# A change to a kernel

A Trainium2 kernel in Tile for eight cores. Each change is traced through the code before it is run; then its result is given, and at the end why.

## The inputs

From the reference program:

~~~python
kernel_name = 'mk_flamingo_gated_d1_seqx_r4_95759a'
_drawn_inputs = setup_float32
def setup_float32(seed: int=0):
    np.random.seed(seed)
    _w = jnp.asarray
    def _rec_inputs():
        import jax
        import jax.numpy as jnp
        _rk = jax.random.key(0)
        x = 7.22e-05 + 1 * jax.random.normal(jax.random.fold_in(_rk, 1), (16, 128, 512), jnp.float32)
        _lenS = 128 - jax.random.randint(jax.random.fold_in(_rk, 7), (16,), 0, max(1, 128 // 4) + 1, jnp.int32)
        _lenS2 = 128 - jax.random.randint(jax.random.fold_in(_rk, 8), (16,), 0, max(1, 128 // 4) + 1, jnp.int32)
        _ctx_2048P = jax.random.normal(jax.random.fold_in(_rk, 11), (16, 16, 512), jnp.float32)
        _ctx_2048c = jax.random.dirichlet(jax.random.fold_in(_rk, 511), 0.3 * jnp.ones((16,), jnp.float32), (16, 128))
        _ctx_2048t = jnp.einsum('bsk,bkd->bsd', _ctx_2048c, _ctx_2048P)
        _ctx_2048t = _ctx_2048t * jax.lax.rsqrt(jnp.mean(jnp.square(_ctx_2048t)) + 1e-12) * 0.953939
        ctx_2048 = 4.13588e-05 + 0.999923 * (_ctx_2048t + 0.3 * jax.random.normal(jax.random.fold_in(_rk, 611), (16, 128, 512), jnp.float32))
        _g = jax.random.normal(jax.random.fold_in(_rk, 9001), (2, 1), jnp.float32)
        _g = jnp.sign(_g) * jnp.maximum(jnp.abs(_g), 1.0) + (_g == 0) * 1.0
        g_xattn = _g[0]
        g_ffn = _g[1]
        return (x, ctx_2048, g_xattn, g_ffn)
    x, ctx_2048, g_xattn, g_ffn = _rec_inputs()
    def _L0_xattn_setup():
        import jax, jax.numpy as jnp
        import numpy as np
        N_HEAD = 8
        key = jax.random.key(0)
        k1, k2, k3 = jax.random.split(key, 3)
        b, d, m = (4, 256, 512)
        c, n = (256, 512)
        q = jax.random.normal(k1, (b, d, m), dtype=jnp.float32)
        k = jax.random.normal(k2, (d // d * b, d, n), dtype=jnp.float32).reshape(b, d, n)
        v = jax.random.normal(k3, (b, c, n), dtype=jnp.float32)
        return {'q': q, 'k': k, 'v': v}
    _L0_xattn_all = _L0_xattn_setup()
    _L0_xattn_in = {k: v for k, v in _L0_xattn_all.items() if k in ()}
    del _L0_xattn_all
    def _L0_ffn_setup():
        import jax, jax.numpy as jnp
        import numpy as np
        B, S, H, E = (4, 512, 512, 8)
        key = jax.random.key(0)
        k_x, k_wg, k_w, k_b = jax.random.split(key, 4)
        x = jax.random.normal(k_x, (B, S, H), dtype=jnp.float32)
        wg = jax.random.normal(k_wg, (H, E), dtype=jnp.float32) * (1.0 / np.sqrt(H))
        W = jax.random.normal(k_w, (E, H, H), dtype=jnp.float32) * (1.0 / np.sqrt(H))
        b = jax.random.normal(k_b, (E, H), dtype=jnp.float32) * 0.01
        return {'x': x, 'wg': wg, 'W': W, 'b': b}
    _L0_ffn_all = _L0_ffn_setup()
    _L0_ffn_in = {k: v for k, v in _L0_ffn_all.items() if k in ('wg', 'W', 'b')}
    del _L0_ffn_all
    return {'x': x, 'ctx_2048': ctx_2048, 'g_xattn': g_xattn, 'g_ffn': g_ffn, 'L0_ffn_wg': _L0_ffn_in['wg'], 'L0_ffn_W': _L0_ffn_in['W'], 'L0_ffn_b': _L0_ffn_in['b']}
def setup_float32(seed=0):
    import zlib
    import numpy as np
    out = dict(_drawn_inputs(seed))
    spreads = {}
    factors = {'L0_ffn_b': 8.0}
    for name, (base, spread) in spreads.items():
        noise = np.random.default_rng([zlib.crc32(name.encode()), seed]).standard_normal(out[name].shape)
        drawn = base * np.exp(spread * noise) if base else spread * noise
        out[name] = jnp.asarray(drawn.astype(out[name].dtype))
    for name, factor in factors.items():
        out[name] = (out[name] * factor).astype(out[name].dtype)
    return out
def setup_inputs():
    return {k: jnp.asarray(v).astype(jnp.bfloat16) for k, v in setup_float32(0).items()}
~~~

## The kernel

This version passes the check below.

~~~python
import concourse.bass as bass
from concourse import mybir
from concourse.masks import make_identity
ALU = mybir.AluOpType
ACTF = mybir.ActivationFunctionType
AX = mybir.AxisListType
BF = mybir.dt.bfloat16
F32 = mybir.dt.float32
U32 = mybir.dt.uint32
GROUPS = [list(range(8))]
SHARD = ("core_a", "core_b", "hbm")
def input_shard_spec():
    return {
        "x": (SHARD, None, None),
        "ctx_2048": (SHARD, None, None),
        "L0_ffn_W": (SHARD, None, None),
    }
def kernel(tc, ins, outs):
    nc = tc.nc
    x, ctx = ins["x"], ins["ctx_2048"]
    W, wg, bias = ins["L0_ffn_W"], ins["L0_ffn_wg"], ins["L0_ffn_b"]
    gx, gf = ins["g_xattn"], ins["g_ffn"]
    out = outs[0]
    V, G, S, T = nc.vector, nc.gpsimd, nc.scalar, nc.tensor
    with (
        tc.sbuf_pool(name="const", bufs=1) as cp,
        tc.sbuf_pool(name="work", bufs=2) as wp,
        tc.sbuf_pool(name="probs", bufs=3) as pp,
        tc.psum_pool(name="ps_s3", bufs=1) as ps3,
        tc.psum_pool(name="ps_s2", bufs=1) as ps2,
        tc.psum_pool(name="ps_a", bufs=1) as psa,
        tc.psum_pool(name="ps_o", bufs=1) as pso,
        tc.psum_pool(name="ps_x", bufs=1) as psx,
    ):
        x0 = [cp.tile([128, 512], BF, name=f"x0{b}") for b in range(2)]
        kk = [cp.tile([128, 512], BF, name=f"kk{b}") for b in range(2)]
        wsb = cp.tile([128, 4, 512], BF, name="wsb")
        wgs = cp.tile([128, 4, 8], BF, name="wgs")
        bsb = cp.tile([40, 512], BF, name="bsb")
        th_in = cp.tile([128, 2], BF, name="th_in")
        th = cp.tile([128, 2], F32, name="th")
        nc.sync.dma_start(out=x0[0][:], in_=x[0])
        S.dma_start(out=kk[0][:], in_=ctx[0])
        nc.sync.dma_start(out=wsb[:], in_=W[0].rearrange("(c p) h -> p c h", p=128))
        S.dma_start(out=x0[1][:], in_=x[1])
        S.dma_start(out=kk[1][:], in_=ctx[1])
        nc.sync.dma_start(out=wgs[:], in_=wg.rearrange("(c p) e -> p c e", p=128))
        nc.sync.dma_start(out=bsb[32:40, :], in_=bias[:, :])
        nc.sync.dma_start(out=th_in[:, 0:1], in_=gx[None, :].to_broadcast([128, 1]))
        xT = [cp.tile([128, 4, 128], BF, name=f"xT{b}") for b in range(2)]
        vT = [cp.tile([128, 4, 8, 17], BF, name=f"vT{b}") for b in range(2)]
        qh = [[cp.tile([128, 512], BF, name=f"qh{b}{p}") for p in range(2)] for b in range(2)]
        dummy = cp.tile([128, 1], F32, name="dummy")
        pidx = cp.tile([128, 1], mybir.dt.int32, name="pidx")
        par_i = cp.tile([128, 1], mybir.dt.int32, name="par_i")
        mpar = cp.tile([128, 2], F32, name="mpar")
        nhalf = cp.tile([128, 1], F32, name="nhalf")
        ident = cp.tile([128, 128], BF, name="ident")
        avg = cp.tile([128, 128], BF, name="avg")
        sel = cp.tile([8, 8, 128], BF, name="sel")
        iota8 = cp.tile([128, 8], F32, name="iota8")
        def consts():
            V.memset(dummy[:], 0.0)
            S.activation(dummy[:], dummy[:], ACTF.Exp)
            G.iota(pidx[:], pattern=[[0, 1]], base=0, channel_multiplier=1)
            G.memset(nhalf[:], -0.5)
            make_identity(nc, ident[:])
            for b in range(2):
                V.memset(vT[b][:, :, :, 16:17], 1.0)
            V.memset(avg[:], 1.0 / 512)
            V.tensor_scalar(par_i[:], pidx[:], 4, 1, ALU.logical_shift_right, ALU.bitwise_and)
            V.tensor_copy(mpar[:, 1:2], par_i[:])
            V.tensor_scalar(mpar[:, 0:1], mpar[:, 1:2], -1.0, 1.0, ALU.mult, ALU.add)
        def consts2():
            G.dma_start(out=th_in[:, 1:2], in_=gf[None, :].to_broadcast([128, 1]))
            G.iota(
                iota8[:], pattern=[[1, 8]], base=0, channel_multiplier=0, allow_small_or_imprecise_dtypes=True
            )
            G.memset(sel[:], 0.0)
            G.affine_select(
                out=sel[:], in_=sel[:], pattern=[[-1, 8], [0, 128]], compare_op=ALU.not_equal,
                fill=1.0, base=0, channel_multiplier=1,
            )
        def rstd_of(dst, var_ap, n):
            ve = wp.tile([128, 1], F32, name="ve")
            V.tensor_scalar(ve[:n], var_ap, 1e-5, None, ALU.add)
            G.tensor_tensor(dst, ve[:n], nhalf[:n], ALU.pow)
        stat = {}
        def prep(b):
            st = wp.tile([128, 6], F32, name="bnst")
            V.bn_stats(st[:], x0[b][:])
            ag = cp.tile([128, 2], F32, name=f"bnag{b}")
            V.bn_aggr(ag[:], st[:])
            rs = wp.tile([128, 1], F32, name="rs")
            rstd_of(rs[:], ag[:, 1:2], 128)
            rm = cp.tile([128, 2], F32, name=f"rm{b}")
            V.tensor_scalar(rm[:], mpar[:], rs[:], None, ALU.mult)
            stat[b] = (ag, rm)
        def prep_q(b, p):
            ag, rm = stat[b]
            V.tensor_scalar(qh[b][p][:], x0[b][:], ag[:, 0:1], rm[:, p : p + 1], ALU.subtract, ALU.mult)
        def tr_v(b):
            tv = psx.tile([128, 4, 128], BF, name="xx")
            for c in range(4):
                T.transpose(tv[:, c], kk[b][:, c * 128 : (c + 1) * 128], ident[:])
            V.tensor_copy(vT[b][:, :, :, 0:16], tv[:].rearrange("p c (h r) -> p c h r", h=8))
        def tr_x(b):
            tx = psx.tile([128, 4, 128], BF, name="xx")
            for c in range(4):
                T.transpose(tx[:, c], x0[b][:, c * 128 : (c + 1) * 128], ident[:])
            V.tensor_copy(xT[b][:], tx[:])
        wT = cp.tile([128, 4, 512], BF, name="wT")
        wall = cp.tile([128, 8, 2048], BF, name="wall")
        def w_tr(c):
            tw = psx.tile([128, 512], BF, name="xx")
            for o in range(4):
                T.transpose(tw[:, o * 128 : (o + 1) * 128], wsb[:, o, c * 128 : (c + 1) * 128], ident[:])
            V.tensor_copy(wT[:, c], tw[:])
        def w_gather():
            with tc.collective(replica_groups=GROUPS, shared_outs=[wall[:]], sems=1) as cc:
                inc = cc.remote_dma_broadcast_einops(
                    wall[:], wT[:].rearrange("p c o -> p (c o)"), remote_sem=cc.sems[0], repeat="R p f -> S p R f"
                )
                cc.wait_inc(cc.sems[0], inc, acquire=[wall[:]])
        items = [(2 * b + p, c, j) for b in range(2) for p in range(2) for c in range(4) for j in range(4)]
        units, i = [], 0
        while i < 64:
            n = 3 if len(units) % 2 == 0 else 2
            units.append(items[i : i + n])
            i += n
        acc = {}
        def qk_exp(u):
            its = units[u]
            n = 3 if u % 2 == 0 else 2
            sp = (ps3 if u % 2 == 0 else ps2).tile([128, n, 512], F32, name=f"s{n}")
            for k, (g, c, j) in enumerate(its):
                b, p = g // 2, g % 2
                T.matmul(
                    sp[:, k], lhsT=kk[b][32 * j : 32 * j + 32, c * 128 : (c + 1) * 128],
                    rhs=qh[b][p][32 * j : 32 * j + 32, :], start=True, stop=True,
                )
            pr = pp.tile([128, n, 512], BF, name=f"p{n}")
            S.activation(pr[:, : len(its)], sp[:, : len(its)], ACTF.Exp, scale=0.25)
            return pr
        def pv(pr, k, g, c, j):
            b, p = g // 2, g % 2
            if c == 0 and j == 0:
                acc[g] = psa.tile([128, 4, 4, 17], F32, name="acc")
            for mc in range(4):
                T.matmul(
                    acc[g][:, mc, j], lhsT=pr[:, k, mc * 128 : (mc + 1) * 128], rhs=vT[b][:, c, 2 * j + p],
                    start=(c == 0 and j == 0 and mc == 0), stop=(c == 3 and j == 3 and mc == 3),
                    skip_group_check=True,
                )
        def act_tiles(nm, dt):
            return [cp.tile([128, 4, 128], dt, name=f"{nm}{b}") for b in range(2)]
        x1T, x1b = act_tiles("x1T", F32), act_tiles("x1b", BF)
        xh, xl, sq = act_tiles("xh", BF), act_tiles("xl", BF), act_tiles("sq", BF)
        def part(t, p):
            return t[:].rearrange("p a (j q r) -> p q a j r", j=4, q=2)[:, p]
        def post_attn(g):
            b, p = g // 2, g % 2
            a = acc[g]
            rec = wp.tile([128, 4, 4], F32, name="rec")
            V.reciprocal(rec[:], a[:, :, :, 16])
            at = wp.tile([128, 4, 4, 16], F32, name="at")
            V.scalar_tensor_tensor(
                at[:].rearrange("p a j r -> p (a j) r"), a[:, :, :, 0:16].rearrange("p a j r -> p (a j) r"),
                th[:, 0:1], rec[:].rearrange("p a j -> p (a j)").unsqueeze(2).to_broadcast([128, 16, 16]),
                ALU.mult, ALU.mult,
            )
            V.tensor_tensor(part(x1T[b], p), at[:], part(xT[b], p), ALU.add)
            V.tensor_copy(part(x1b[b], p), part(x1T[b], p))
        def center(g):
            b, p = g // 2, g % 2
            m = psx.tile([128, 4, 16], F32, name="xx")
            for mc in range(4):
                T.matmul(m[:], lhsT=avg[:], rhs=part(x1b[b], p)[:, mc], start=mc == 0, stop=mc == 3)
            xc = wp.tile([128, 4, 4, 16], F32, name="xc")
            V.tensor_tensor(xc[:], part(x1T[b], p), m[:].unsqueeze(1).to_broadcast([128, 4, 4, 16]), ALU.subtract)
            V.tensor_copy(part(xh[b], p), xc[:])
            V.tensor_tensor(part(xl[b], p), xc[:], part(xh[b], p), ALU.subtract)
            V.tensor_tensor(part(sq[b], p), part(xh[b], p), part(xh[b], p), ALU.mult)
        def ffn(b):
            n = 128
            tail = b == 1
            center(2 * b + 1)
            yield 150, 1700, False
            lg = psx.tile([n, 9], F32, name="xx")
            for mc in range(4):
                T.matmul(lg[:, 0:8], lhsT=xh[b][:, mc], rhs=wgs[:, mc], start=mc == 0, stop=False, skip_group_check=True)
                T.matmul(lg[:, 0:8], lhsT=xl[b][:, mc], rhs=wgs[:, mc], start=False, stop=False, skip_group_check=True)
            for mc in range(4):
                T.matmul(lg[:, 8:9], lhsT=sq[b][:, mc], rhs=avg[:, 0:1], start=False, stop=mc == 3, skip_group_check=True)
            rs = wp.tile([n, 1], F32, name="rs2")
            rstd_of(rs[:], lg[:, 8:9], n)
            ls = wp.tile([n, 8], F32, name="ls")
            V.tensor_copy(ls[:], lg[:, 0:8])
            mx = wp.tile([n, 8], F32, name="mx")
            V.max(mx[:], ls[:])
            mi = wp.tile([n, 8], U32, name="mi")
            V.max_index(mi[:], mx[:], ls[:])
            mif = wp.tile([n, 1], F32, name="mif")
            V.tensor_copy(mif[:], mi[:, 0:1])
            nm = wp.tile([n, 1], F32, name="nm")
            V.tensor_scalar(nm[:], mx[:, 0:1], rs[:], -1.0, ALU.mult, ALU.mult)
            ex = wp.tile([n, 8], F32, name="ex")
            sm = wp.tile([n, 1], F32, name="sm")
            S.activation(ex[:], ls[:], ACTF.Exp, bias=nm[:], scale=rs[:], accum_out=sm[:])
            gt = wp.tile([n, 1], F32, name="gt")
            V.reciprocal(gt[:], sm[:])
            V.tensor_tensor(gt[:], gt[:], th[:n, 1:2], ALU.mult)
            cc = wp.tile([n, 40], BF, name="cc")
            V.memset(cc[:], 0.0)
            V.tensor_scalar(cc[:, 32:40], iota8[:n], mif[:], gt[:], ALU.is_equal, ALU.mult)
            V.tensor_scalar(cc[:, 0:8], cc[:, 32:40], rs[:], None, ALU.mult)
            yield 350, 2500, False
            ct = psx.tile([40, n], BF, name="xx")
            T.transpose(ct[:], cc[:], ident[:n, :n])
            cs = wp.tile([40, n], BF, name="cs")
            V.tensor_copy(cs[:], ct[:])
            yield 80, 400, False
            xm = wp.tile([128, 8, 4, n], BF, name="xm")
            for h in range(2):
                mp = psx.tile([128, 4, n], F32, name="xx")
                for e in range(4):
                    T.matmul(mp[:, e], lhsT=sel[:, h * 4 + e], rhs=cs[0:8], start=True, stop=True)
                ms = wp.tile([128, 4, n], BF, name="ms")
                if tail:
                    S.copy(ms[:], mp[:])
                else:
                    V.tensor_copy(ms[:], mp[:])
                for e in range(4):
                    V.tensor_tensor(
                        xm[:, h * 4 + e], xh[b][:],
                        ms[:, e].unsqueeze(1).to_broadcast([128, 4, n]), ALU.mult
                    )
                yield 500, 800, False
            ov = out.rearrange("(r b) t f -> b t r f", b=2)[b]
            pieces = [(0, 512)] if b == 0 else [(0, 256), (256, 512)]
            ys = []
            for lo, hi in pieces:
                f = hi - lo
                if not tail:
                    o = pso.tile([128, 512], F32, name="o")
                elif lo == 0:
                    o = ps2.tile([128, 2, 512], F32, name="s2")[:, 0, 0:f]
                else:
                    o = ps3.tile([128, 3, 512], F32, name="s3")[:, 0, 0:f]
                for mc in range(lo // 128, hi // 128):
                    T.matmul(
                        o[:, mc * 128 - lo : mc * 128 - lo + 128], lhsT=x1b[b][:, mc], rhs=ident[:],
                        start=mc == lo // 128, stop=False, skip_group_check=True,
                    )
                T.matmul(
                    o[:, 0:f], lhsT=cs[32:40], rhs=bsb[32:40, lo:hi],
                    start=False, stop=False, skip_group_check=True,
                )
                yield 600, 0, True
                for e in range(8):
                    for mc in range(4):
                        T.matmul(
                            o[:, 0:f], lhsT=xm[:, e, mc], rhs=wall[:, e, mc * 512 + lo : mc * 512 + hi],
                            start=False, stop=e == 7 and mc == 3, skip_group_check=True,
                        )
                        yield f * 0.52 + 16, 0, True
                y = cp.tile([128, f], BF, name=f"y{b}{lo}")
                if tail:
                    hf = f // 2
                    S.copy(y[:, 0:hf], o[:, 0:hf])
                    V.tensor_copy(y[:, hf:f], o[:, hf:f])
                else:
                    V.tensor_copy(y[:], o[:, 0:f])
                ys.append((y, lo, hi))
            evs = [cp.tile([128, 8, hi - lo], BF, name=f"ev{b}{lo}") for _, lo, hi in ys]
            with tc.collective(replica_groups=GROUPS, shared_outs=[ev[:] for ev in evs], sems=len(ys)) as cc2:
                incs = [
                    cc2.remote_dma_broadcast_einops(ev[:], y[:], remote_sem=sem, repeat="R p f -> S p R f")
                    for ev, (y, lo, hi), sem in zip(evs, ys, cc2.sems)
                ]
                for ev, (y, lo, hi), sem, inc in zip(evs, ys, cc2.sems, incs):
                    cc2.wait_inc(sem, inc, acquire=[ev[:]])
                    nc.sync.dma_start(out=ov[:, :, lo:hi], in_=ev[:])
            yield 0, 0, True
        class Task:
            def __init__(self, gen, ready):
                self.gen, self.ready, self.bulk = gen, ready, False
        back = []
        now = 0.0
        def run_back(budget):
            used = 0.0
            while True:
                for t in list(back):
                    if t.ready <= now + used and (not t.bulk or used < budget):
                        break
                else:
                    return used
                try:
                    cost, delay, t.bulk = next(t.gen)
                    used += cost
                    t.ready = now + used + delay
                except StopIteration:
                    back.remove(t)
        def once(fn, cost):
            fn()
            yield cost, 0, False
        PE, ACT, DVE, POOL = (
            mybir.EngineType.PE, mybir.EngineType.Activation, mybir.EngineType.DVE, mybir.EngineType.Pool,
        )
        nu = len(units)
        prs, pend = {}, []
        bulk_on = False
        with tc.manual_schedule(engines={PE, ACT, DVE, POOL}):
            consts()
            prep(0)
            prep_q(0, 0)
            tr_v(0)
            consts2()
            prs[0] = qk_exp(0)
            w_tr(0)
            prs[1] = qk_exp(1)
        with tc.manual_schedule(engines={PE, ACT}):
            back += [Task(once(lambda c=c: w_tr(c), 450), c * 1000) for c in range(1, 4)]
            back.append(Task(once(w_gather, 0), 4001))
            prep_q(0, 1)
            prep(1)
            back.append(Task(once(lambda: tr_x(0), 450), 5000))
            for p in range(2):
                prep_q(1, p)
            back.append(Task(once(lambda: tr_v(1), 450), 8000))
            back.append(Task(once(lambda: tr_x(1), 450), 10000))
            for u in range(nu + 3):
                t_exp, t_pe = 0.0, 0.0
                if u < nu:
                    t_exp = len(units[u]) * 427 + 50
                if u + 1 < nu and u + 1 not in prs:
                    prs[u + 1] = qk_exp(u + 1)
                    t_pe += 480 if bulk_on else 645
                if u == 4:
                    S.activation(th[:], th_in[:], ACTF.Tanh)
                if 1 <= u <= nu:
                    pend += [(prs[u - 1], k, it) for k, it in enumerate(units[u - 1])]
                hold = False
                while pend and not hold:
                    pr, k, it = pend.pop(0)
                    pv(pr, k, *it)
                    t_pe += 108
                    if it[1] == 3 and it[2] == 3:
                        post_attn(it[0])
                        hold = True
                        if it[0] % 2 == 0:
                            back.append(Task(once(lambda g=it[0]: center(g), 150), now + 2500))
                        else:
                            back.append(Task(ffn(it[0] // 2), now + 2200))
                bulk_on = any(t.bulk for t in back)
                bg = run_back(max(t_exp - t_pe, 500 if bulk_on else 0))
                now += max(t_exp, t_pe + bg)
            while back:
                if run_back(200) == 0:
                    now += 100
~~~

## The check

Each version is built for the chip and then run in the instruction-level simulator with its race detector on. The run must end, and the outputs must be finite and agree with the reference within bounds. A version can fail by a data race, a semaphore race, a deadlock, NaN or inf, wrong values, a read of memory that it has not written, or a refusal by the build. The simulator fills memory that was never written with NaN and refuses most reads of bytes that still belong to an earlier tile. Tile gives a tile its slot at its first write; tiles of one tag take their slots in the order in which the code first writes them, while other ready work may be reordered; a deadlock over slots is found when the kernel is built. The race detector takes semaphore waits and drains, with what follows from them, as order. Queue order serves between TensorE's matmuls and transposes, except in the row-tile case below; on another engine it does not order a compute instruction's write after an earlier compute instruction's read, whatever the distance. It also counts as data races, when nothing orders them, two engines on one PSUM bank and 32-partition quadrant, reads included; two matmuls from different row tiles of one tiling mode into one bank and quadrant; and two Pool instructions in which different Q7 cores both read or both write the same 16 partitions, the cores being counted from each operand's start partition. A wait on an engine's compute instruction covers its earlier compute instructions. Most reads of SBUF or PSUM bytes last written under another tensor's name are refused, padding included.

## Change 1, to the kernel above

~~~diff
--- before.py
+++ after.py
@@ -1,3 +1,4 @@
+import math
 import concourse.bass as bass
 from concourse import mybir
 from concourse.masks import make_identity
@@ -58,6 +59,7 @@
         ident = cp.tile([128, 128], BF, name="ident")
         avg = cp.tile([128, 128], BF, name="avg")
         sel = cp.tile([8, 8, 128], BF, name="sel")
+        ebase = cp.tile([128, 1], F32, name="ebase")
         iota8 = cp.tile([128, 8], F32, name="iota8")
         def consts():
             V.memset(dummy[:], 0.0)
@@ -68,11 +70,11 @@
             for b in range(2):
                 V.memset(vT[b][:, :, :, 16:17], 1.0)
             V.memset(avg[:], 1.0 / 512)
+            V.memset(ebase[:], math.e)
             V.tensor_scalar(par_i[:], pidx[:], 4, 1, ALU.logical_shift_right, ALU.bitwise_and)
             V.tensor_copy(mpar[:, 1:2], par_i[:])
             V.tensor_scalar(mpar[:, 0:1], mpar[:, 1:2], -1.0, 1.0, ALU.mult, ALU.add)
         def consts2():
-            G.dma_start(out=th_in[:, 1:2], in_=gf[None, :].to_broadcast([128, 1]))
             G.iota(
                 iota8[:], pattern=[[1, 8]], base=0, channel_multiplier=0, allow_small_or_imprecise_dtypes=True
             )
@@ -81,6 +83,7 @@
                 out=sel[:], in_=sel[:], pattern=[[-1, 8], [0, 128]], compare_op=ALU.not_equal,
                 fill=1.0, base=0, channel_multiplier=1,
             )
+            G.dma_start(out=th_in[:, 1:2], in_=gf[None, :].to_broadcast([128, 1]))
         def rstd_of(dst, var_ap, n):
             ve = wp.tile([128, 1], F32, name="ve")
             V.tensor_scalar(ve[:n], var_ap, 1e-5, None, ALU.add)
@@ -202,11 +205,17 @@
             V.max_index(mi[:], mx[:], ls[:])
             mif = wp.tile([n, 1], F32, name="mif")
             V.tensor_copy(mif[:], mi[:, 0:1])
-            nm = wp.tile([n, 1], F32, name="nm")
-            V.tensor_scalar(nm[:], mx[:, 0:1], rs[:], -1.0, ALU.mult, ALU.mult)
             ex = wp.tile([n, 8], F32, name="ex")
             sm = wp.tile([n, 1], F32, name="sm")
-            S.activation(ex[:], ls[:], ACTF.Exp, bias=nm[:], scale=rs[:], accum_out=sm[:])
+            if tail:
+                nm = wp.tile([n, 1], F32, name="nm")
+                V.tensor_scalar(nm[:], mx[:, 0:1], rs[:], -1.0, ALU.mult, ALU.mult)
+                S.activation(ex[:], ls[:], ACTF.Exp, bias=nm[:], scale=rs[:], accum_out=sm[:])
+            else:
+                df = wp.tile([n, 8], F32, name="df")
+                V.tensor_scalar(df[:], ls[:], mx[:, 0:1], rs[:], ALU.subtract, ALU.mult)
+                G.tensor_tensor(ex[:], ebase[:n].to_broadcast([n, 8]), df[:], ALU.pow)
+                V.reduce_sum(sm[:], ex[:], axis=AX.X)
             gt = wp.tile([n, 1], F32, name="gt")
             V.reciprocal(gt[:], sm[:])
             V.tensor_tensor(gt[:], gt[:], th[:n, 1:2], ALU.mult)
@@ -221,7 +230,7 @@
             V.tensor_copy(cs[:], ct[:])
             yield 80, 400, False
             xm = wp.tile([128, 8, 4, n], BF, name="xm")
-            for h in range(2):
+            def masks(h):
                 mp = psx.tile([128, 4, n], F32, name="xx")
                 for e in range(4):
                     T.matmul(mp[:, e], lhsT=sel[:, h * 4 + e], rhs=cs[0:8], start=True, stop=True)
@@ -232,12 +241,12 @@
                     V.tensor_copy(ms[:], mp[:])
                 for e in range(4):
                     V.tensor_tensor(
-                        xm[:, h * 4 + e], xh[b][:],
-                        ms[:, e].unsqueeze(1).to_broadcast([128, 4, n]), ALU.mult
+                        xm[:, h * 4 + e], xh[b][:], ms[:, e].unsqueeze(1).to_broadcast([128, 4, n]), ALU.mult
                     )
-                yield 500, 800, False
+            masks(0)
+            yield 400, 900, False
             ov = out.rearrange("(r b) t f -> b t r f", b=2)[b]
-            pieces = [(0, 512)] if b == 0 else [(0, 256), (256, 512)]
+            pieces = [(0, 512)] if b == 0 else [(0, 384), (384, 512)]
             ys = []
             for lo, hi in pieces:
                 f = hi - lo
@@ -253,10 +262,12 @@
                         start=mc == lo // 128, stop=False, skip_group_check=True,
                     )
                 T.matmul(
-                    o[:, 0:f], lhsT=cs[32:40], rhs=bsb[32:40, lo:hi],
-                    start=False, stop=False, skip_group_check=True,
+                    o[:, 0:f], lhsT=cs[32:40], rhs=bsb[32:40, lo:hi], start=False, stop=False, skip_group_check=True
                 )
-                yield 600, 0, True
+                if lo == 0:
+                    yield 700, 500, False
+                    masks(1)
+                    yield 400, 0, True
                 for e in range(8):
                     for mc in range(4):
                         T.matmul(
@@ -285,76 +296,112 @@
         class Task:
             def __init__(self, gen, ready):
                 self.gen, self.ready, self.bulk = gen, ready, False
-        back = []
-        now = 0.0
-        def run_back(budget):
-            used = 0.0
-            while True:
-                for t in list(back):
-                    if t.ready <= now + used and (not t.bulk or used < budget):
-                        break
-                else:
-                    return used
-                try:
-                    cost, delay, t.bulk = next(t.gen)
-                    used += cost
-                    t.ready = now + used + delay
-                except StopIteration:
-                    back.remove(t)
         def once(fn, cost):
             fn()
             yield cost, 0, False
+        back = []
+        def step_back(t, bulk_ok):
+            for task in list(back):
+                if task.ready > t or (task.bulk and not bulk_ok):
+                    continue
+                try:
+                    cost, delay, task.bulk = next(task.gen)
+                except StopIteration:
+                    back.remove(task)
+                    return 0.0
+                task.ready = t + cost + delay
+                return cost
+            return None
         PE, ACT, DVE, POOL = (
             mybir.EngineType.PE, mybir.EngineType.Activation, mybir.EngineType.DVE, mybir.EngineType.Pool,
         )
         nu = len(units)
-        prs, pend = {}, []
-        bulk_on = False
+        prs, pend, exp_end = {}, [], {}
+        state = {"pe": 0.0, "hold": 0.0}
+        def add(fn, cost, ready):
+            back.append(Task(once(fn, cost), ready))
+        def qk_step(u):
+            warm = any(t.bulk for t in back)
+            prs[u] = qk_exp(u)
+            state["pe"] += 480 if warm else 645
+            exp_end[u] = max(exp_end.get(u - 1, 0.0), state["pe"] + 200) + len(units[u]) * 427 + 50
+        def pv_step():
+            while pend:
+                pr, k, it = pend[0]
+                if it[1] == 0 and it[2] == 0 and state["pe"] < state["hold"]:
+                    break
+                pend.pop(0)
+                pv(pr, k, *it)
+                state["pe"] += 105
+                if it[1] == 3 and it[2] == 3:
+                    g = it[0]
+                    post_attn(g)
+                    state["hold"] = state["pe"] + 800
+                    if g % 2 == 0:
+                        add(lambda: center(g), 150, state["pe"] + (1700 if g == 0 else 6500))
+                    else:
+                        back.append(Task(ffn(g // 2), state["pe"] + 1700))
+        def settle():
+            while back:
+                if step_back(1e9, True) is None:
+                    break
+        def fill(until, least):
+            n = 0
+            while back and (state["pe"] + 100 < until or n < least):
+                c = step_back(state["pe"], True)
+                if c is None:
+                    if least and not any(t.bulk for t in back):
+                        least = 0
+                    if state["pe"] + 100 >= until:
+                        break
+                    state["pe"] += 50
+                else:
+                    n += c > 0
+                    state["pe"] += c
+        def unit_step(u):
+            if u > 0:
+                bulk = any(t.bulk for t in back)
+                fill(exp_end.get(u - 1, exp_end[min(u - 1, nu - 1)]), 1 if bulk else 0)
+                state["pe"] = max(state["pe"], exp_end[u - 1] + 150 if u <= nu else 0)
+            if u + 1 < nu:
+                qk_step(u + 1)
+            if u == 4:
+                S.activation(th[:], th_in[:], ACTF.Tanh)
+            if 1 <= u <= nu:
+                pend.extend((prs[u - 1], k, it) for k, it in enumerate(units[u - 1]))
+            pv_step()
+        def w_chain():
+            for c in range(4):
+                w_tr(c)
+                yield 430, 700, False
+            w_gather()
+            yield 0, 0, False
+        def late_prep():
+            prep(1)
+            for p in range(2):
+                prep_q(1, p)
         with tc.manual_schedule(engines={PE, ACT, DVE, POOL}):
             consts()
             prep(0)
             prep_q(0, 0)
             tr_v(0)
+            qk_step(0)
+            unit_step(0)
             consts2()
-            prs[0] = qk_exp(0)
-            w_tr(0)
-            prs[1] = qk_exp(1)
+            back.append(Task(w_chain(), 0))
+            add(lambda: (prep_q(0, 1), late_prep()), 0, 1500)
+            add(lambda: tr_x(0), 430, 4500)
+            for u in range(1, 6):
+                unit_step(u)
+            settle()
         with tc.manual_schedule(engines={PE, ACT}):
-            back += [Task(once(lambda c=c: w_tr(c), 450), c * 1000) for c in range(1, 4)]
-            back.append(Task(once(w_gather, 0), 4001))
-            prep_q(0, 1)
-            prep(1)
-            back.append(Task(once(lambda: tr_x(0), 450), 5000))
-            for p in range(2):
-                prep_q(1, p)
-            back.append(Task(once(lambda: tr_v(1), 450), 8000))
-            back.append(Task(once(lambda: tr_x(1), 450), 10000))
-            for u in range(nu + 3):
-                t_exp, t_pe = 0.0, 0.0
-                if u < nu:
-                    t_exp = len(units[u]) * 427 + 50
-                if u + 1 < nu and u + 1 not in prs:
-                    prs[u + 1] = qk_exp(u + 1)
-                    t_pe += 480 if bulk_on else 645
-                if u == 4:
-                    S.activation(th[:], th_in[:], ACTF.Tanh)
-                if 1 <= u <= nu:
-                    pend += [(prs[u - 1], k, it) for k, it in enumerate(units[u - 1])]
-                hold = False
-                while pend and not hold:
-                    pr, k, it = pend.pop(0)
-                    pv(pr, k, *it)
-                    t_pe += 108
-                    if it[1] == 3 and it[2] == 3:
-                        post_attn(it[0])
-                        hold = True
-                        if it[0] % 2 == 0:
-                            back.append(Task(once(lambda g=it[0]: center(g), 150), now + 2500))
-                        else:
-                            back.append(Task(ffn(it[0] // 2), now + 2200))
-                bulk_on = any(t.bulk for t in back)
-                bg = run_back(max(t_exp - t_pe, 500 if bulk_on else 0))
-                now += max(t_exp, t_pe + bg)
+            add(lambda: tr_v(1), 430, 8000)
+            add(lambda: tr_x(1), 430, 10000)
+            for u in range(6, nu + 1):
+                unit_step(u)
+            while pend:
+                state["pe"] = max(state["pe"], state["hold"])
+                pv_step()
             while back:
-                if run_back(200) == 0:
-                    now += 100
+                c = step_back(state["pe"], True)
+                state["pe"] += 50 if c is None else c
~~~

### Trace

1. Hunks in order.
   - `import math`, a new const tile `ebase` [128,1] F32, and `V.memset(ebase[:], math.e)`.
   - `consts2`: the `th_in[:, 1:2]` DMA moves behind the iota and select.
   - `ffn`: for b=0, the Exp on ScalarE becomes `df`, a Pool pow and `reduce_sum`. `nm` stays for the tail.
   - `masks(h)` replaces the loop over h, with `masks(1)` moved behind the bias matmul of the first piece. It touches `xx`, `ms`, `xm`.
   - Tail pieces become (0,384) and (384,512), touching the s2 and s3 banks, `y` and `ev`.
   - The scheduler is rewritten: `step_back`, `qk_step`, `pv_step`, `settle`, `fill`, `unit_step`, `w_chain`, `late_prep`. The first manual section now runs through u=5 and ends with `settle()`. This moves the emission points of `w_tr`, `w_gather`, `tr_x`, `tr_v` and the prep functions.

2. `ebase` and pow. `V.memset(ebase...)` in `consts()` writes all 128 partitions before any `ffn`. The Pool op reads `ebase[:n].to_broadcast([n, 8])` and `df`, both F32 in SBUF and both starting at partition 0, so each Q7 core stays on its own 16 partitions. `df` is (ls − max)·rs ≤ 0, so e**df lies in (0,1] and the maximum gives 1. `sm` is then at least 1, and its reciprocal is finite. The two pointer scalars `mx[:, 0:1]` and `rs[:]` share a dtype, which the Trainium skill's page on DVE scalar operands requires. Nothing fails here.

3. `th_in`. The only reader is `S.activation(th[:], th_in[:], ACTF.Tanh)` at u==4. Both columns are written earlier in the code: column 0 by the sync DMA, column 1 in `consts2()`, which stands before `for u in range(1, 6)`. Closed by that order.

4. Tail pieces. For (0,384), `mc` runs 0..2 with output columns 0, 128, 256. For (384,512), `mc` is 3 with column 384−384=0. `o` is `[:, 0, 0:384]` or `[:, 0, 0:128]`, each inside one 2 KiB bank. The `y` halves are 192 and 64. `start` is true only at `mc == lo // 128`, so one clear per bank. Does `masks(1)` disturb `o`? Its matmuls go to the `psx` bank, while `o` sits in `pso`, s2 or s3. For row tiles, `cs[32:40]` writes `o` and `cs[0:8]` writes `mp`, in different banks. No fault.

5. `masks(1)` against `xm`: `xm[:, 4..7]` is written before the e loop, since `if lo == 0: ... masks(1)` precedes `for e in range(8)`. The second tail piece reuses the complete `xm`. Fine.

6. Scheduler, by hand. Is `qh[0][1]` written before unit 6, which holds items 15, 16, 17, the first of g=1?
   - `qk_step(0)`: pe=645, exp_end[0]=845+1331=2176.
   - `unit_step(0)`: pe=1290, exp_end[1]=2176+904=3080.
   - Then back = w_chain (ready 0), prep lambda (1500), tr_x(0) (4500).
   - u=1: `fill(2176, 0)`: 1390<2176, so w_chain runs `w_tr(0)`, with ready=1290+430+700=2420 and pe=1720. Then the prep lambda runs at cost 0 and is removed on the next call. The rest is None, adding 50 up to 2120. pe=max(2120, 2326)=2326. `qk_step(2)` gives 2971, exp_end[2]=3171+1331=4502. Three pv give 3286.
   So `qh[0][1]` and all of `late_prep` are emitted at u=1, well ahead of unit 6.

7. Continuing, to see where `w_chain` stands at the end of the section.
   - u=2: `fill(3080, 0)`: 3386<3080 is false, so nothing runs. `qk_step(3)` gives 3931, exp_end[3]=5406. Two pv give 4141.
   - u=3: `fill(4502)`: 4241<4502, so `w_tr(1)` runs, with ready 5271 and pe 4571. Then pe=4652, `qk_step(4)` gives 5297, exp_end[4]=5497+1331=6828, and pv gives 5612.
   - u=4: `fill(5406)`: 5712 is not below it, so nothing runs. `qk_step(5)` gives 6257, and pv gives 6467.
   - u=5: `fill(6828)`: 6567<6828, so `w_tr(2)` runs and pe=6897. The loop stops.
   On entry to `settle()`, `w_tr(3)`, `w_gather` and `tr_x(0)` are still not emitted.

8. Does `settle()` empty the list? It calls `step_back(1e9, True)` with a fixed t, and `step_back` sets `task.ready = t + cost + delay`.
   - Call 1: w_chain emits `w_tr(3)` and yields (430, 700, False), so its ready becomes 1e9+1130.
   - Call 2: `task.ready > t` skips w_chain. `tr_x(0)` is emitted, and its ready becomes 1e9+430.
   - Call 3: both tasks have `ready > 1e9`, so it returns None and `settle` breaks.
   `w_gather()` comes after the fourth yield of `w_chain`, so it has not been called. It waits for a time of 1e9+1130.

9. When is that time reached? In the second section the clock is `state["pe"]`, about 7–8 thousand at the start, growing by roughly a thousand per unit. All `fill` calls pass `state["pe"]`, so w_chain is skipped throughout. Only the final `while back:` loop, adding 50 per idle step, climbs to 1e9+1130 after some 2·10^7 idle steps. Meanwhile `Task(ffn(g // 2), state["pe"] + 1700)` for b=0 and b=1 becomes ready at ordinary times and runs to its end, long before.

10. Who writes `wall` before `ffn` reads it? The reads are `rhs=wall[:, e, mc * 512 + lo : mc * 512 + hi]`. The only writer in the kernel is `remote_dma_broadcast_einops(wall[:], ...)` inside `w_gather`, with `acquire=[wall[:]]` on its wait. In code order that call now stands after every matmul of both `ffn` generators. Dependencies follow code order, so the matmuls get no dependence on the gather. The gather becomes a later write that must follow those reads. The bulk matmuls read 128 × 8 × 2048 BF16 that nothing has written.

11. Remaining places. `tr_x(0)` is emitted in `settle`, before `post_attn(0)` at u=7. `tr_v(1)` (ready 8000) and `tr_x(1)` (ready 10000) are normal tasks, early against g=2. The leftover tr_x generator only ends late. `pv_step` holds a new group back by at least 800, and `p3`/`p2` have three slots each. Nothing further is found there.

12. Weighing. The certain fault, on every schedule, is the use of `wall` before its only write, caused by `settle()` leaving w_chain at 1e9+1130. The forecast is a read of never-written memory at the first `wall` matmul of `ffn(0)`. Less likely forms of the same fault are NaN reaching the output, or the build stopping over a tile that has no slot at its first read, as a cycle or a refusal. The printed lines do not show which guard comes first, but an unwritten read is the direct description.

Verdict before the run: it reads memory that it has not written, or goes out of bounds (chance of passing: 4 in 100).

### Result

The version read memory that it had not written, or went out of bounds.

~~~text
concourse.bass_interp.WorkerFailure: Worker process crashed during simulation: 1 (exit code 1), 2 (exit code 1), 3 (exit code 1), 4 (exit code 1), 5 (exit code 1), 6 (exit code 1), 7 (exit code 1), 8 (exit code 1)
Worker 1 raised RuntimeError: Attempt to read data for sbuf tensor wall_154 (id: 34) accessed memory that's uninitialized
(The other workers' errors are in this exception's `raised`, and on stderr.)
~~~

## Trying a fix

Steps 8 to 10 found this: settle() keeps t at 1e9, so w_chain becomes ready at 1e9+1130 and w_gather() follows both ffn readers; hence wall_154 uninitialized on workers 1 to 8. A repair must finish the chain before unit 6. An infinite t drains it, under the engine set that has built this collective.

~~~diff
--- before.py
+++ after.py
@@ -344,5 +344,5 @@
         def settle():
             while back:
-                if step_back(1e9, True) is None:
+                if step_back(float("inf"), True) is None:
                     break
         def fill(until, least):
@@ -394,6 +394,6 @@
             for u in range(1, 6):
                 unit_step(u)
+        with tc.manual_schedule(engines={PE, ACT}):
             settle()
-        with tc.manual_schedule(engines={PE, ACT}):
             add(lambda: tr_v(1), 430, 8000)
             add(lambda: tr_x(1), 430, 10000)
~~~

With t infinite, a stepped task gets an infinite ready time, which is not above t, so each generator runs to its end: w_tr(3), w_gather, then tr_x(0), all before unit 6. The matmuls of ffn(0) then wait for the acquired wall. Running settle() under {PE, ACT} keeps the collective out of the fixed Pool and DVE order. No tile is added. The risk left is a fault the crash hid, in the Pool pow, the 384/128 pieces or masks(1). Chance of passing: 84 in 100.

The patched version passed the check.

The run confirms that the patch cures the order: `w_gather()` now precedes the `wall` reads (not run on a chip). The try's "must finish the chain before unit 6" is too strict: any emission before the first `wall` matmul of `ffn(0)` would do. The two edits ran only together, so the move is not shown to be needed. It gives up the fixed DVE and Pool order for what `settle()` emits.

## Why change 1 failed

The deciding rule is a settled fact about the collectives: `acquire=[wall[:]]` makes only later accesses wait, so matmuls that stand earlier in the code get no order after the gather. In the kernel before the change, `Task(once(w_gather, 0), 4001)` kept a ready time on the ordinary clock. By the code a chip would be harmed too: the weights would be whatever SBUF held (not run).

The trace in hindsight. The forecast was right, by the real cause. Steps 8 to 10 decided it. The recount agrees: exp_end 2176, 3080, 4502, 5406, 6828, and pe 6897 after `w_tr(2)`. Step 6 is loose in one place, since item 15 is the last of g=0 and only items 16 and 17 are the first of g=1; the forecast does not rest on it. The result settles step 12's open doubt: the simulator's unwritten-read check stops the run, so the build had accepted the version and no NaN check came first. The patched version shows that the Pool pow, the late `masks(1)` and the 384/128 split pass the simulator.

To carry over. When emission is driven by a hand-made clock, check that a drain loop empties multi-step generators: a step that re-arms `ready` from a huge fixed time can strand the rest, here the only write of a buffer read later.
